# A change to a kernel

A Trainium2 kernel in raw Bass. Each change is traced through the code before it is run; then its result is given, and at the end why.

## The inputs

From the reference program:

~~~python
kernel_name = 'mk_vit_tower_cls_d1_tok_img768_r4_0b9cc5'
~~~

The reference program's inputs, by name, type and shape:

~~~text
x: float32 [16, 3, 96, 96]
cls_tok: float32 [1, 1, 192]
L0_tok_ln_gamma: float32 [3840]
L0_tok_ln_beta: float32 [3840]
L0_tok_W: float32 [192, 3840]
L0_tok_b: float32 [192]
L0_attn_wq: float32 [192, 192]
L0_attn_wk: float32 [192, 192]
L0_attn_wv: float32 [192, 192]
L0_attn_wo: float32 [192, 192]
L0_ffn_Wg: float32 [8, 192]
L0_ffn_bg: float32 [8]
L0_ffn_Wqkv: float32 [576, 192]
L0_ffn_bqkv: float32 [576]
L0_ffn_Wproj: float32 [192, 192]
L0_ffn_bproj: float32 [192]
L0_ffn_A: float32 [8, 16, 192]
L0_ffn_ba: float32 [8, 16]
L0_ffn_Bm: float32 [8, 576, 16]
L0_ffn_bb: float32 [8, 576]
~~~

## The kernel

This version passes the check below. Parts that the changes do not touch are left out, as marked.

~~~python
from contextlib import ExitStack
import concourse.bass as bass
from concourse import mybir
from concourse.alu_op_type import AluOpType as ALU
F32 = mybir.dt.float32
F32R = mybir.dt.float32r
BF16 = mybir.dt.bfloat16
U32 = mybir.dt.uint32
ACT = mybir.ActivationFunctionType
AX_X = mybir.AxisListType.X
P = 128
IMG = 16
CH = 3
GRID = 6
ROWS = 2 * GRID
WINS = GRID + 1
NPATCH = GRID * GRID
SEQ = NPATCH + 1
DIM = 192
HEADS = 12
HD = DIM // HEADS
EXP = 8
RANK = 16
TILES = IMG // 2
SLOT = 64
PDIM = 16 * 16 * 5 * CH
LN_EPS = 1e-5
LIN = DIM + EXP + 1
KB = DIM - P + EXP + 1
HALF = IMG // 2 * NPATCH
PAIR = 4 * HD
SMAX_SCALE = HD ** -0.5
C_ID = 0
C_SELW = C_ID + P
C_SELB = C_SELW + P
C_STACK = C_SELB + P
C_COS = C_STACK + 64
C_SIN = C_COS + HD
C_TOK = C_SIN + HD
C_NTOK = C_TOK + 1
C_ONE = C_NTOK + 1
C_W0 = C_ONE + 1
C_W1 = C_W0 + 1
C_SELS = C_W1 + 1
C_IOTA = C_SELS + 2
C_HALF = C_IOTA + EXP
C_MEAN = C_HALF + TILES
C_MASK = C_MEAN + 1
C_N = C_MASK + 6 * SEQ
L_QKV1 = 0
L_O1 = L_QKV1 + 2 * 3 * DIM
L_QKV2 = L_O1 + 2 * DIM
L_AR = L_QKV2 + 3 * 3 * DIM
L_P2 = L_AR + 2 * (P + EXP)
L_BAR = L_P2 + 2 * DIM
L_BP = L_BAR + P + EXP
L_N = L_BP + DIM
def vit_tower(nc, x, tokw, tokgb, lnb, cls, lw, con, out):
    with ExitStack() as ctx:
        def sb(name, shape, dt=F32):
            return ctx.enter_context(nc.sbuf_tensor(name, shape, dt))
        def sem(name):
            return ctx.enter_context(nc.semaphore(name))
# ... lines 64 to 74 left out
        cn = sb("cn", [P, C_N])
        mk = sb("mk", [P, P + 6 * SEQ], BF16)
        lws = sb("lws", [P, L_N])
        eT = sb("eT", [P, 2, TILES, P])
        rows = sb("rows", [P, DIM])
        wmean = sb("wmean", [P, DIM])
        stT = sb("stT", [P, TILES, P])
        bmrep = sb("bmrep", [P, DIM])
        st = sb("st", [P, 8, TILES])
        hid = sb("hid", [P, TILES, DIM])
# ... lines 85 to 87 left out
        xn = sb("xn", [P, 2, LIN + 7])
        xT = sb("xT", [P, 2, P])
        xwT = sb("xwT", [P, P])
        hwT = sb("hwT", [P, P])
        hal = sb("hal", [P, P + EXP])
# ... lines 93 to 97 left out
        qr = sb("qr", [P, 2, 24, 32])
        vs = sb("vs", [P, 2, HEADS, HD + 1])
        qT = sb("qT", [P, 2, 3, P])
        kT = sb("kT", [P, 2, 3, P])
        pr = sb("pr", [P, 6, 2, SLOT])
        mx = sb("mx", [P, HEADS])
        pT = sb("pT", [P, 6, 2, SLOT])
        rec = sb("rec", [P, 2, 6])
        on = sb("on", [P, 2, 6, HD])
        oT = sb("oT", [96, 2, P])
        pso = ctx.enter_context(nc.psum_tensor("pso", [P, 2, 512], F32))
        ppt = ctx.enter_context(nc.psum_tensor("ppt", [P, 2, 512], F32))
        bank = [pso[:, 0, :], pso[:, 1, :], ppt[:, 0, :], ppt[:, 1, :]]
        bank += [ctx.enter_context(nc.psum_tensor(f"bank{i}", [P, 512], F32)) for i in range(4, 8)]
        ident = cn[:, C_ID:C_ID + P]
        identb = mk[:, 0:P]
        maskb = mk[:, P:P + 6 * SEQ]
        d_x = [sem(f"d_x{c}") for c in range(CH)]
        d_w = [sem(f"d_w{c}") for c in range(CH)]
        d_gb, d_cn, d_misc, d_lw, d_out = sem("d_gb"), sem("d_cn"), sem("d_misc"), sem("d_lw"), sem("d_out")
# ... lines 118 to 129 left out
        v_rope = sem("v_rope")
        g_qr = sem("g_qr")
        g_bias = sem("g_bias")
        a_kt = sem("a_kt")
        a_qr = sem("a_qr")
        v_p = sem("v_p")
        v_on = sem("v_on")
        v_h = sem("v_h")
        v_lg = sem("v_lg")
# ... lines 139 to 142 left out
        a_eT = sem("a_eT")
        a_stT = sem("a_stT")
        a_xt = sem("a_xt")
        a_v = sem("a_v")
        a_qt = sem("a_qt")
        a_e = sem("a_e")
        a_pt = sem("a_pt")
        a_ot = sem("a_ot")
        a_re = sem("a_re")
        a_hw = sem("a_hw")
# ... lines 153 to 162 left out
        p_xt = sem("p_xt")
        p_qk = sem("p_qk")
        p_v = sem("p_v")
# ... lines 166 to 169 left out
        p_o = sem("p_o")
        p_ot = sem("p_ot")
        p_pr = sem("p_pr")
        p_ar = sem("p_ar")
        p_hw = sem("p_hw")
        block = ctx.enter_context(nc.Block())
        UNITS = 2 * TILES
        def gv(c):
            return gb[:, 10 * c:10 * c + 10, 0:1].to_broadcast([P, 10, DIM])
        @block.sync
        def _(sp):
            sp.dma_start(gb[:], tokgb).then_inc(d_gb, 16)
            for c in range(CH):
                sp.dma_start(win[:, c], tokw[:, c]).then_inc(d_w[c], 16)
            sp.dma_start(lws[:], lw).then_inc(d_lw, 16)
            for t in range(TILES):
                sp.wait_ge(v_h, TILES + t + 1)
                sp.dma_start(out[t], hid[:, t, :]).then_inc(d_out, 16)
            sp.wait_ge(d_out, 16 * TILES)
        @block.gpsimd
        def _(pool):
            nc.gpsimd.memset(qr[:], 0.0).then_inc(g_fill, 1)
            nc.gpsimd.memset(pr[:], 0.0).then_inc(g_fill, 1)
            nc.gpsimd.memset(pT[:], 1.0).then_inc(g_fill, 1)
            nc.gpsimd.memset(vs[:], 1.0).then_inc(g_fill, 1)
            nc.gpsimd.memset(xn[:], 1.0).then_inc(g_fill, 1)
            pool.wait_ge(d_cn, 16)
            nc.gpsimd.tensor_copy(mk[:, 0:P], cn[:, C_ID:C_ID + P])
            nc.gpsimd.tensor_copy(mk[:, P:P + 6 * SEQ], cn[:, C_MASK:C_N]).then_inc(g_fill, 1)
            pool.wait_ge(d_x[0], 16)
            pool.wait_ge(d_x[1], 16)
            nc.gpsimd.tensor_tensor(xsum[:], xin[:, 0], xin[:, 1], ALU.add).then_inc(g_sum, 1)
            pool.wait_ge(a_sq, 2)
            nc.gpsimd.tensor_tensor(xsq[:, 1], xsq[:, 0], xsq[:, 1], ALU.add).then_inc(g_sum, 1)
            pool.wait_ge(d_x[2], 16)
            pool.wait_ge(g_sum, 1)
            nc.gpsimd.tensor_tensor(xsum[:], xsum[:], xin[:, 2], ALU.add).then_inc(g_sum, 1)
            pool.wait_ge(a_sq, 3)
            pool.wait_ge(g_sum, 2)
            nc.gpsimd.tensor_tensor(xsq[:, 1], xsq[:, 1], xsq[:, 0], ALU.add).then_inc(g_sum, 1)
            pool.wait_ge(v_var, 1)
            nc.gpsimd.tensor_tensor(st[:, 3, :], st[:, 2, :], cn[:, C_HALF:C_HALF + TILES], ALU.pow).then_inc(g_rstd0, 1)
            def root(u):
                pool.wait_ge(v_mv, u + 1)
                if u >= 2:
                    pool.wait_ge(v_xn, u - 1)
                nc.gpsimd.tensor_tensor(mv[:, u % 2, 3:4], mv[:, u % 2, 2:3], cn[:, C_HALF:C_HALF + 1],
                                        ALU.pow).then_inc(g_rstd, 1)
            def rotate(u):
                h = HD // 2
                pool.wait_ge(v_rope, u + 1)
                if u >= 2:
                    pool.wait_ge(p_kt, u - 1)
                nc.gpsimd.tensor_tensor(qr[:, u % 2, :, 0:h], rc[:, :, 0:h], rs[:, :, h:HD], ALU.subtract)
                nc.gpsimd.tensor_tensor(qr[:, u % 2, :, h:HD], rc[:, :, h:HD], rs[:, :, 0:h], ALU.add).then_inc(g_qr, 1)
            def add_bias(u):
                pool.wait_ge(v_xn, u + 1)
                pool.wait_ge(d_lw, 16)
                nc.gpsimd.tensor_tensor(hid[:, u % TILES, :], hid[:, u % TILES, :], lws[:, L_BP:L_BP + DIM],
                                        ALU.add).then_inc(g_bias, 1)
            for u in range(UNITS):
                if u < TILES:
                    root(u)
                if u + 1 >= TILES and u + 1 < UNITS:
                    root(u + 1)
                    add_bias(u + 1)
                if u < TILES:
                    rotate(u)
        @block.scalar
        def _(act):
            for c in range(CH):
                act.dma_start(xin[:, c], x[:, c]).then_inc(d_x[c], 16)
                if c == 0:
                    act.dma_start(cn[:], con).then_inc(d_cn, 16)
            act.dma_start(brow[:], lnb).then_inc(d_misc, 16)
            act.dma_start(clsT[:], cls).then_inc(d_misc, 16)
            for c in range(CH):
                act.wait_ge(d_x[c], 16)
                nc.scalar.activation(xh[:, c], xin[:, c], ACT.Copy).then_inc(a_xh, 1)
                act.wait_ge(v_wg, c + 1)
                nc.scalar.activation(ws[:, c, :, 0:P], wg[:, c % 2, 0:8, 0:P], ACT.Copy)
                nc.scalar.activation(ws[:, c, :, 2 * P:2 * P + 64], wg[:, c % 2, 0:8, P:DIM], ACT.Copy).then_inc(a_wh, 1)
                if c == 2:
                    act.wait_ge(g_sum, 2)
                nc.scalar.activation(xsq[:, c % 2], xin[:, c], ACT.Square).then_inc(a_sq, 1)
            act.wait_ge(v_fill, 3)
            act.wait_ge(p_st, 1)
            for i in range(2):
                nc.scalar.activation(
                    stT[:, 4 * i:4 * i + 4, :].rearrange("p t (s q) -> p t s q", s=2)[:, :, :, 0:NPATCH],
                    bank[5 + i][:, 0:HALF].rearrange("p (t s q) -> p t s q", t=4, s=2), ACT.Copy).then_inc(a_stT, 1)
            act.wait_ge(p_emb, 1)
            for i in range(2):
                nc.scalar.activation(
                    eT[:, 0, 4 * i:4 * i + 4, :].rearrange("p t (s q) -> p t s q", s=2)[:, :, :, 0:NPATCH],
                    bank[i][:, 0:HALF].rearrange("p (t s q) -> p t s q", t=4, s=2), ACT.Copy).then_inc(a_eT, 1)
            def xt_evac(u):
                act.wait_ge(p_xt, u + 1)
                if u >= 1:
                    act.wait_ge(p_v, u)
                nc.scalar.activation(xT[0:64, 1, :], bank[5][0:64, P:2 * P], ACT.Copy)
                nc.scalar.activation(xT[:, 0, :], bank[5][:, 0:P], ACT.Copy).then_inc(a_xt, 1)
            def router_exp(u):
                act.wait_ge(v_lg, u - TILES + 1)
                nc.scalar.activation(rt[:, 2, :], rt[:, 1, :], ACT.Exp, accum_out=rt[:, 3, 0:1]).then_inc(a_re, 1)
            def hw_evac(u):
                act.wait_ge(p_hw, u - TILES + 1)
                nc.scalar.activation(xwT[0:KB, :], bank[5][0:KB, P:2 * P], ACT.Copy)
                nc.scalar.activation(hwT[:], bank[5][:, 0:P], ACT.Copy).then_inc(a_hw, 1)
            def qr_evac(u):
                act.wait_ge(p_qk, u + 1)
                act.wait_ge(p_kt, u - 1)
                nc.scalar.activation(qr[:, u % 2, :, 0:HD], bank[6][:, 0:2 * DIM].rearrange("p (g d) -> p g d", d=HD),
                                     ACT.Copy).then_inc(a_qr, 1)
            def v_evac(u):
                act.wait_ge(g_fill, 4)
                act.wait_ge(p_v, u + 1)
                if u >= 2:
                    act.wait_ge(p_o, u - 1)
                nc.scalar.activation(vs[:, u % 2, :, 0:HD],
                                     bank[7][:, 0:DIM].rearrange("p (h d) -> p h d", d=HD), ACT.Copy).then_inc(a_v, 1)
            def qkt_evac(u):
                act.wait_ge(p_qt, u + 1)
                if u >= 2:
                    act.wait_ge(p_s, u - 1)
                nc.scalar.activation(qT[:, u % 2].rearrange("p b t -> p (b t)"), bank[5][:, 0:3 * P],
                                     ACT.Copy).then_inc(a_qt, 1)
                act.wait_ge(p_kt, u + 1)
                nc.scalar.activation(kT[:, u % 2].rearrange("p b t -> p (b t)"), bank[6][:, 0:3 * P],
                                     ACT.Copy).then_inc(a_kt, 1)
            def exps(u):
                act.wait_ge(v_p, u + 1)
                nc.scalar.activation(pr[:, :, :, 0:SEQ], pr[:, :, :, 0:SEQ], ACT.Exp, scale=SMAX_SCALE).then_inc(a_e, 1)
            def pt_evac(u):
                act.wait_ge(g_fill, 3)
                act.wait_ge(p_pt, u + 1)
                if u >= 1:
                    act.wait_ge(p_o, u)
                nc.scalar.activation(pT[:].rearrange("p (y b) s q -> p y (b s) q", y=2)[:, :, :, 0:SEQ],
                                     ppt[:, :, 0:3 * P].rearrange("p y (g q) -> p y g q", q=SLOT)[:, :, :, 0:SEQ],
                                     ACT.Copy).then_inc(a_pt, 1)
            def ot_evac(u):
                act.wait_ge(p_ot, u + 1)
                nc.scalar.activation(oT[:].rearrange("p s (i q) -> p i s q", i=2),
                                     bank[4][0:96, 0:2 * P].rearrange("p (i s q) -> p i s q", i=2, s=2),
                                     ACT.Copy).then_inc(a_ot, 1)
            for u in range(UNITS + 2):
                a, b = u - 1, u - 2
                if b >= 0:
                    pt_evac(b)
                if TILES <= u < UNITS:
                    xt_evac(u)
                if 0 <= a < UNITS:
                    qkt_evac(a)
                if u < TILES:
                    xt_evac(u)
                if b >= 0:
                    ot_evac(b)
                if TILES <= u < UNITS:
                    router_exp(u)
                if TILES <= u < UNITS:
                    hw_evac(u)
                if 0 <= a < UNITS:
                    exps(a)
                if TILES <= u < UNITS:
                    qr_evac(u)
                if u < UNITS:
                    v_evac(u)
        @block.vector
        def _(dve):
            made = [0]
            def mark(ins):
                ins.then_inc(v_self, 1)
                made[0] += 1
                return made[0]
            def after(n):
                dve.wait_ge(v_self, n)
# ... lines 347 to 349 left out
            z = mark(nc.vector.memset(stT[:], 0.0))
            nc.vector.memset(eT[:], 0.0).then_inc(v_fill, 1)
            dve.wait_ge(d_gb, 16)
            for c in range(CH):
# ... lines 354 to 388 left out
            after(m)
            m = mark(nc.vector.tensor_tensor(st[:, 4, :], st[:, 0, :], st[:, 0, :], ALU.mult))
            after(m)
            m = mark(nc.vector.tensor_tensor(st[:, 5, :], st[:, 1, :], st[:, 4, :], ALU.subtract))
            after(m)
            nc.vector.tensor_scalar(st[:, 2, :], st[:, 5, :], 0.0, LN_EPS, ALU.max, ALU.add).then_inc(v_var, 1)
            dve.wait_ge(g_rstd0, 1)
            m = mark(nc.vector.tensor_scalar(st[:, 6, :], st[:, 3, :], cn[:, C_TOK:C_TOK + 1],
                                             cn[:, C_NTOK:C_NTOK + 1], ALU.mult, ALU.add))
            after(m)
            after(m_rep)
            def token(u):
                dve.wait_ge(p_ht, u + 1)
                m = mark(nc.vector.scalar_tensor_tensor(hid[:, u, :], bank[7][:, 0:DIM], st[:, 6, u:u + 1],
                                                        bmrep[:], ALU.mult, ALU.add))
                after(m)
            def stats(u):
                if u >= TILES:
                    dve.wait_ge(v_h, u - TILES + 1)
                m = mark(nc.vector.bn_stats(bns[:, u % 2, :], hid[:, u % TILES, :]))
                after(m)
                m = mark(nc.vector.bn_aggr(mv[:, u % 2, 0:2], bns[:, u % 2, :]))
                after(m)
                nc.vector.tensor_scalar(mv[:, u % 2, 2:3], mv[:, u % 2, 1:2], LN_EPS, None, ALU.add).then_inc(v_mv, 1)
            def normalise(u):
                if u == 0:
                    dve.wait_ge(g_fill, 5)
                dve.wait_ge(g_rstd, u + 1)
                if u >= 2:
                    dve.wait_ge(p_xt, u - 1)
                if u >= TILES + 2:
                    dve.wait_ge(p_hw, u - TILES - 1)
                nc.vector.tensor_scalar(xn[:, u % 2, 0:DIM], hid[:, u % TILES, :], mv[:, u % 2, 0:1],
                                        mv[:, u % 2, 3:4], ALU.subtract, ALU.mult).then_inc(v_xn, 1)
            def rope(u):
                if u == 0:
                    dve.wait_ge(g_fill, 1)
                else:
                    dve.wait_ge(g_qr, u)
                dve.wait_ge(p_qk, u + 1)
                src = bank[6][:, 0:2 * DIM].rearrange("p (g d) -> p g d", d=HD)
                cos = cn[:, C_COS:C_COS + HD].unsqueeze(1).to_broadcast([P, 24, HD])
                sin = cn[:, C_SIN:C_SIN + HD].unsqueeze(1).to_broadcast([P, 24, HD])
                nc.vector.tensor_tensor(rc, src, cos, ALU.mult)
                nc.vector.tensor_tensor(rs, src, sin, ALU.mult).then_inc(v_rope, 1)
            def softmax_shift(u):
                dve.wait_ge(g_fill, 2)
                dve.wait_ge(p_s, u + 1)
                if u >= 1:
                    dve.wait_ge(p_pt, u)
                s = pso[:, :, 0:6 * SEQ].rearrange("p y (g k) -> p y g k", k=SEQ)
                m = mark(nc.vector.tensor_reduce(mx[:].rearrange("p (y g) -> p y g", y=2), s, AX_X, ALU.max))
                after(m)
                nc.vector.tensor_tensor(
                    pr[:].rearrange("p (y b) i k -> p y (b i) k", y=2)[:, :, :, 0:SEQ], s,
                    mx[:].rearrange("p (y g) -> p y g", y=2).unsqueeze(3).to_broadcast([P, 2, 6, SEQ]),
                    ALU.subtract).then_inc(v_p, 1)
            def divide(u):
                dve.wait_ge(p_o, u + 1)
                o = pso[:, :, 0:6 * (HD + 1)].rearrange("p i (g d) -> p i g d", d=HD + 1)
                m = mark(nc.vector.reciprocal(rec[:].unsqueeze(3), o[:, :, :, HD:HD + 1]))
                if u >= 1:
                    dve.wait_ge(p_ot, u)
                after(m)
                nc.vector.tensor_tensor(on[:], o[:, :, :, 0:HD], rec[:].unsqueeze(3).to_broadcast([P, 2, 6, HD]),
                                        ALU.mult).then_inc(v_on, 1)
            def residual(u):
                t = u % TILES
                dve.wait_ge(p_pr, u + 1)
                if u >= TILES:
                    dve.wait_ge(g_bias, u - TILES + 1)
                nc.vector.tensor_tensor(hid[:, t, :], hid[:, t, :], bank[4][:, 2 * P:2 * P + DIM],
                                        ALU.add).then_inc(v_h, 1)
            def router(u):
                n = u - TILES
                b = u % 2
                lg = hal[:, P:P + EXP]
                iota = cn[:, C_IOTA:C_IOTA + EXP]
                dve.wait_ge(p_ar, n + 1)
                dve.wait_ge(d_lw, 16)
                m = mark(nc.vector.tensor_tensor(hal[:], bank[7][:, 0:P + EXP], lws[:, L_BAR:L_BAR + P + EXP], ALU.add))
                after(m)
                m = mark(nc.vector.max(rt[:, 0, :], lg))
                after(m)
                nc.vector.tensor_scalar(rt[:, 1, :], lg, rt[:, 0, 0:1], None, ALU.subtract).then_inc(v_lg, 1)
                m = mark(nc.vector.max_index(rti[:], rt[:, 0, :], lg))
                after(m)
                m = mark(nc.vector.tensor_copy(rt[:, 5, 0:2], rti[:, 0:2]))
                after(m)
                nc.vector.tensor_scalar(rt[:, 6, :], iota, rt[:, 5, 0:1], 2.0, ALU.is_equal, ALU.mult)
                m = mark(nc.vector.tensor_scalar(rt[:, 7, :], iota, rt[:, 5, 1:2], 2.0, ALU.is_equal, ALU.mult))
                dve.wait_ge(a_re, n + 1)
                mr = mark(nc.vector.reciprocal(rt[:, 3, 1:2], rt[:, 3, 0:1]))
                after(m)
                m = mark(nc.vector.tensor_tensor(rt[:, 4, :], rt[:, 6, :], rt[:, 7, :], ALU.add))
                after(m)
                m = mark(nc.vector.scalar_tensor_tensor(xn[:, b, DIM:DIM + EXP], rt[:, 2, :], rt[:, 3, 1:2], rt[:, 4, :],
                                                        ALU.mult, ALU.mult))
                after(m)
                nc.vector.tensor_tensor(hw[:].rearrange("p (e r) -> p e r", r=RANK),
                                        hal[:, 0:P].rearrange("p (e r) -> p e r", r=RANK),
                                        xn[:, b, DIM:DIM + EXP].unsqueeze(2).to_broadcast([P, EXP, RANK]),
                                        ALU.mult).then_inc(v_hw, 1)
            for u in range(UNITS + 2):
                a, b = u - 1, u - 2
                if u < TILES:
                    token(u)
                    stats(u)
                if b >= 0:
                    divide(b)
                if u < TILES:
                    normalise(u)
                if TILES <= u < UNITS:
                    router(u)
                if 0 <= a < UNITS:
                    softmax_shift(a)
                if b >= 0:
                    residual(b)
                if TILES <= u + 1 < UNITS:
                    stats(u + 1)
                if u < TILES:
                    rope(u)
                if TILES <= u + 1 < UNITS:
                    normalise(u + 1)
        @block.tensor
        def _(pe):
            xhv = xh[:].rearrange("p c (i r m) -> p c i r m", r=ROWS, m=WINS)
            xlv = xl[:].rearrange("p c (i r m) -> p c i r m", r=ROWS, m=WINS)
            def cells(a):
                i0, i1 = (1, GRID) if a == 0 else (0, GRID - 1) if a == 3 else (0, GRID)
                r0 = 2 * i0 - 1 + a
                return i0, i1, slice(r0, r0 + 2 * (i1 - i0) - 1, 2)
            def moving(v, a, half, ih):
                return v[:, 8 * ih:8 * ih + 8, cells(a)[2], half:half + GRID]
            def patches(b, a):
                i0, i1, _ = cells(a)
                return b[:, 0:HALF].rearrange("p (n i j) -> p n i j", i=GRID, j=GRID)[:, :, i0:i1, :]
            pe.wait_ge(v_fill, 1)
            pe.wait_ge(d_gb, 16)
            def row_sums(c):
                for k in range(10):
                    n = 10 * c + k
                    g = n % 4
                    mm = pe.matmul(bank[4][32 * g:32 * g + 2, 0:DIM], gb[:, n, :], win[:, c, k, :],
                                   start=(n < 4), stop=(n >= CH * 10 - 4), tile_position=(0, 32 * g))
                return mm
            for c in range(CH):
                pe.wait_ge(d_w[c], 16)
                mm = row_sums(c)
                if c == CH - 1:
                    mm.then_inc(p_rows, 1)
                pe.wait_ge(v_xl, c + 1)
                pe.wait_ge(v_wl, c + 1)
                order = [*range(8)] if c < CH - 1 else [4, 5, 6, 7, 0, 1, 2, 3]
                for k in order:
# ... lines 544 to 546 left out
                    for part, v, b0 in ((0, xhv, 0), (0, xlv, 0), (1, xhv, 0), (2, xhv, 2), (2, xlv, 2)):
                        for ih in range(2):
                            opens = first and v is xhv and part != 1
                            closes = last and ((part == 1) or (part == 2 and v is xlv))
                            mm = pe.matmul(patches(bank[b0 + ih], a), ws[:, c, k, part * P:(part + 1) * P],
                                           moving(v[:, c], a, half, ih), start=opens, stop=closes)
            mm.then_inc(p_emb, 1)
            pe.wait_ge(v_fill, 2)
            pe.wait_ge(d_cn, 16)
            pe.wait_ge(g_sum, 4)
            planes = [v.rearrange("p (i r m) -> p i r m", r=ROWS, m=WINS) for v in (xsum[:], xsq[:, 1])]
            for n, a in enumerate((1, 0, 3, 2)):
                for ih in range(2):
                    for g in range(4):
                        half = g % 2
                        w = C_ONE if a in (0, 3) else C_W0 + half
                        mm = pe.matmul(patches(bank[5 + ih][32 * g:32 * g + 1, :], a), cn[:, w:w + 1],
                                       moving(planes[g // 2], a, half, ih), start=(n == 0), stop=(n == 3),
                                       tile_position=(0, 32 * g))
            mm.then_inc(p_st, 1)
            pe.wait_ge(v_rows, 1)
            pe.wait_ge(d_misc, 32)
            pe.matmul(bank[4][:, 0:DIM], cn[:, C_SELW:C_SELW + P], rows[:], start=True, stop=True)
            pe.matmul(bank[4][:, DIM:2 * DIM], cn[:, C_SELB:C_SELB + P], rows[:], start=True, stop=False)
            pe.matmul(bank[4][:, DIM:2 * DIM], brow[:, DIM:DIM + P], brow[:, 0:DIM],
                      start=False, stop=True).then_inc(p_rep, 1)
            pe.wait_ge(a_stT, 2)
            for t in range(TILES):
                mm = pe.matmul(bank[6][:, 2 * t:2 * t + 2], stT[:, t, :], cn[:, C_SELS:C_SELS + 2], start=True, stop=True)
            mm.then_inc(p_sp, 1)
            pe.wait_ge(a_eT, 2)
            pe.wait_ge(v_eT, 2)
            pe.wait_ge(d_lw, 16)
            def embed_token(u):
                if u >= 1:
                    pe.wait_ge(a_v, u)
                pe.transpose(bank[7][:, 0:P], eT[:, 0, u, :], ident)
                pe.matmul(bank[7][:, P:DIM], eT[:, 1, u, :], cn[:, C_STACK:C_STACK + 64], start=False, stop=False,
                          skip_group_check=True)
                pe.matmul(bank[7][:, 0:DIM], stT[:, u, :], wmean[:], start=False, stop=True,
                          skip_group_check=True).then_inc(p_ht, 1)
            def x_transpose(u):
                pe.wait_ge(v_xn, u + 1)
                if u >= TILES:
                    pe.wait_ge(a_hw if u > TILES else a_qt, u - TILES if u > TILES else u - 1)
                elif u >= 1:
                    pe.wait_ge(a_qt, u)
                pe.transpose(bank[5][:, 0:P], xn[:, u % 2, 0:P], ident)
                pe.transpose(bank[5][0:64, P:2 * P], xn[:, u % 2, P:DIM], ident).then_inc(p_xt, 1)
            def qkv(u):
                if u < TILES:
                    pe.wait_ge(a_xt, u + 1)
                    w = lws[:, L_QKV1:L_O1].rearrange("p (k n) -> p k n", k=2)
                    parts = [(xT[:, 0, :], w[:, 0]), (xT[0:64, 1, :], w[0:64, 1])]
                else:
                    pe.wait_ge(a_hw, u - TILES + 1)
                    w = lws[:, L_QKV2:L_AR].rearrange("p (k n) -> p k n", k=3)
                    parts = [(xT[:, 0, :], w[:, 0]), (xwT[0:KB, :], w[0:KB, 1]), (hwT[:], w[:, 2])]
                if u >= 1:
                    pe.wait_ge(a_kt, u)
                for n, (l, r) in enumerate(parts):
                    mm = pe.matmul(bank[6][:, 0:2 * DIM], l, r[:, 0:2 * DIM], start=(n == 0), stop=(n == len(parts) - 1))
                mm.then_inc(p_qk, 1)
                for n, (l, r) in enumerate(parts):
                    mm = pe.matmul(bank[7][:, 0:DIM], l, r[:, 2 * DIM:3 * DIM], start=(n == 0), stop=(n == len(parts) - 1))
                mm.then_inc(p_v, 1)
            def low_rank(u):
                pe.wait_ge(a_xt, u + 1)
                pe.wait_ge(a_v, u)
                w = lws[:, L_AR:L_P2].rearrange("p (k n) -> p k n", k=2)
                pe.matmul(bank[7][:, 0:P + EXP], xT[:, 0, :], w[:, 0], start=True, stop=False)
                pe.matmul(bank[7][:, 0:P + EXP], xT[0:64, 1, :], w[0:64, 1], start=False, stop=True).then_inc(p_ar, 1)
            def hw_transpose(u):
                pe.wait_ge(v_hw, u - TILES + 1)
                pe.wait_ge(a_xt, u + 1)
                pe.transpose(bank[5][:, 0:P], hw[:], ident)
                pe.transpose(bank[5][0:KB, P:2 * P], xn[:, u % 2, P:LIN], ident).then_inc(p_hw, 1)
            def qk_transpose(u):
                if u < TILES:
                    pe.wait_ge(g_qr, u + 1)
                else:
                    pe.wait_ge(a_qr, u - TILES + 1)
                q = qr[:, u % 2].rearrange("p (k b g) d -> p k b (g d)", k=2, b=3)
                if u + 1 >= TILES:
                    pe.wait_ge(a_xt, min(u + 2, UNITS))
                for b in range(3):
                    mm = pe.transpose(bank[5][:, b * P:(b + 1) * P], q[:, 0, b, :], ident)
                mm.then_inc(p_qt, 1)
                for b in range(3):
                    mm = pe.transpose(bank[6][:, b * P:(b + 1) * P], q[:, 1, b, :], ident)
                mm.then_inc(p_kt, 1)
            def scores(u):
                pe.wait_ge(a_qt, u + 1)
                pe.wait_ge(a_kt, u + 1)
                if u >= 1:
                    pe.wait_ge(v_on, u)
                else:
                    pe.wait_ge(a_eT, 2)
                masked = u < TILES
                if masked:
                    pe.wait_ge(g_fill, 6)
                    for y in range(2):
                        pe.matmul(bank[y][:, 0:6 * SEQ], identb, maskb, start=True, stop=True,
                                  skip_group_check=True)
                for b in range(3):
                    for i in range(2):
                        for r in range(4):
                            y, s = r // 2, r % 2
                            col = (2 * b + i) * SEQ
                            mm = pe.matmul(bank[y][SLOT * s:SLOT * s + SLOT, col:col + SEQ],
                                           qT[32 * r:32 * r + HD, u % 2, b, SLOT * i:SLOT * i + SLOT],
                                           kT[32 * r:32 * r + HD, u % 2, b, SLOT * i:SLOT * i + SEQ],
                                           start=not masked, stop=True,
                                           tile_position=(32 * r, SLOT * s), skip_group_check=True)
                mm.then_inc(p_s, 1)
            def p_transpose(u):
                pe.wait_ge(a_e, u + 1)
                if u >= 1:
                    pe.wait_ge(a_pt, u)
                for g in range(6):
                    mm = pe.transpose(bank[2 + g // 3][:, (g % 3) * P:(g % 3) * P + P],
                                      pr[:, g].rearrange("p i k -> p (i k)"), ident)
                mm.then_inc(p_pt, 1)
            def attend(u):
                pe.wait_ge(a_pt, u + 1)
                pe.wait_ge(a_v, u + 1)
                pe.wait_ge(v_p, u + 1)
                for g in range(6):
                    y, b = g // 3, g % 3
                    for i in range(2):
                        for s in range(2):
                            h = 4 * b + 2 * y + s
                            mm = pe.matmul(bank[i][SLOT * s:SLOT * s + SLOT, g * (HD + 1):(g + 1) * (HD + 1)],
                                           pT[SLOT * i:SLOT * i + SEQ, g, s, :],
                                           vs[SLOT * i:SLOT * i + SEQ, u % 2, h, :],
                                           start=True, stop=True, tile_position=(SLOT * i, SLOT * s))
                mm.then_inc(p_o, 1)
            def o_transpose(u):
                pe.wait_ge(v_on, u + 1)
                if u >= 1:
                    pe.wait_ge(v_h, u)
                    pe.wait_ge(a_ot, u)
                for i in range(2):
                    mm = pe.transpose(bank[4][0:96, i * P:(i + 1) * P], on[:, i].rearrange("p g d -> p (g d)"), ident)
                mm.then_inc(p_ot, 1)
            def project(u):
                pe.wait_ge(a_ot, u + 1)
                at = L_O1 if u < TILES else L_P2
                for s in range(2):
                    mm = pe.matmul(bank[4][:, 2 * P:2 * P + DIM], oT[:, s, :], lws[0:96, at + s * DIM:at + (s + 1) * DIM],
                                   start=(s == 0), stop=(s == 1))
                mm.then_inc(p_pr, 1)
            for u in range(UNITS + 2):
                a, b = u - 1, u - 2
                if u < TILES:
                    embed_token(u)
                elif u < UNITS:
                    x_transpose(u)
                if b >= 0:
                    attend(b)
                if TILES <= u < UNITS:
                    low_rank(u)
                if 0 <= a < UNITS:
                    qk_transpose(a)
                if u < TILES:
                    x_transpose(u)
                if b >= 0:
                    o_transpose(b)
                if 0 <= a < UNITS:
                    scores(a)
                if b >= 0:
                    project(b)
                if TILES <= u < UNITS:
                    hw_transpose(u)
                if u < UNITS:
                    qkv(u)
                if 0 <= a < UNITS:
                    p_transpose(a)
def shape_constants():
    import numpy as np
    c = np.zeros((P, C_N), np.float32)
    tok = np.arange(P) % SLOT
    real = (tok < NPATCH).astype(np.float32)
    c[:, C_ID:C_ID + P] = np.eye(P)
    for g in range(4):
        c[32 * g, C_SELW:C_SELW + P] = 1
        c[32 * g + 1, C_SELB:C_SELB + P] = real
        c[32 * g, C_SELS + g // 2] = 1 / PDIM
    c[0, C_MEAN] = c[32, C_MEAN] = -1 / PDIM
    c[:, C_STACK:C_STACK + 64] = np.tile(np.eye(64), (2, 1))
    pos = np.where(tok < NPATCH, tok + 1, 0).astype(np.float32)
    freq = np.float32(10000.0) ** (-np.arange(0, HD, 2, dtype=np.float32) / HD)
    ang = (pos[:, None] * freq[None, :]).astype(np.float32)
    c[:, C_COS:C_COS + HD] = np.tile(np.cos(ang), (1, 2))
    c[:, C_SIN:C_SIN + HD] = np.tile(np.sin(ang), (1, 2))
    c[:, C_TOK], c[:, C_NTOK], c[:, C_ONE] = real, 1 - real, 1
    right = np.arange(P) >= 64
    c[:, C_W0], c[:, C_W1] = 1 + right, 2 - right
    c[:, C_IOTA:C_IOTA + EXP] = np.arange(EXP)
    c[:, C_HALF:C_HALF + TILES] = -0.5
    place = np.r_[np.arange(1, SEQ), 0]
    hidden = np.where(place[None, :] > place[:, None], np.float32(-1e30), np.float32(0))
    for s in range(2):
        c[SLOT * s:SLOT * s + SEQ, C_MASK:C_N] = np.tile(hidden, (1, 6))
    return c
def kernel(**inputs):
# ... lines 753 to 783 left out
    def put(at, w):
        n = w.shape[1]
        lw[:, at:at + n] = w[:P]
        lw[:w.shape[0] - P, at + n:at + 2 * n] = w[P:]
# ... lines 788 to 804 left out
    args = [nc.dram_tensor(k, v.shape, mybir.dt.from_np(v.dtype), kind="ExternalInput").ap() for k, v in arrays.items()]
    out = nc.dram_tensor("out", (TILES, P, DIM), F32, kind="ExternalOutput").ap()
# ... lines 807 to 811 left out
~~~

## The check

Each version is built for the chip and then run in the instruction-level simulator with its race detector on. The run must end, and the outputs must be finite and agree with the reference within bounds. A version can fail by a data race, a semaphore race, a deadlock, NaN or inf, wrong values, a read of memory that it has not written, or a refusal by the build. The simulator fills memory that was never written with NaN and refuses most reads of bytes that still belong to an earlier tile.

## Change 1, to the kernel above

~~~diff
--- before.py
+++ after.py
@@ -107,8 +107,10 @@
         oT = sb("oT", [96, 2, P])
         pso = ctx.enter_context(nc.psum_tensor("pso", [P, 2, 512], F32))
         ppt = ctx.enter_context(nc.psum_tensor("ppt", [P, 2, 512], F32))
-        bank = [pso[:, 0, :], pso[:, 1, :], ppt[:, 0, :], ppt[:, 1, :]]
-        bank += [ctx.enter_context(nc.psum_tensor(f"bank{i}", [P, 512], F32)) for i in range(4, 8)]
+        bank4 = ctx.enter_context(nc.psum_tensor("bank4", [P, 512], F32))
+        psk = ctx.enter_context(nc.psum_tensor("psk", [P, 2, 512], F32))
+        bank7 = ctx.enter_context(nc.psum_tensor("bank7", [P, 512], F32))
+        bank = [pso[:, 0, :], pso[:, 1, :], ppt[:, 0, :], ppt[:, 1, :], bank4, psk[:, 0, :], psk[:, 1, :], bank7]
         ident = cn[:, C_ID:C_ID + P]
         identb = mk[:, 0:P]
         maskb = mk[:, P:P + 6 * SEQ]
@@ -267,8 +269,8 @@
                 act.wait_ge(p_xt, u + 1)
                 if u >= 1:
                     act.wait_ge(p_v, u)
-                nc.scalar.activation(xT[0:64, 1, :], bank[5][0:64, P:2 * P], ACT.Copy)
-                nc.scalar.activation(xT[:, 0, :], bank[5][:, 0:P], ACT.Copy).then_inc(a_xt, 1)
+                nc.scalar.activation(xT[0:64, 1, :], bank[4][0:64, 3 * P:4 * P], ACT.Copy)
+                nc.scalar.activation(xT[:, 0, :], bank[4][:, 2 * P:3 * P], ACT.Copy).then_inc(a_xt, 1)
             def router_exp(u):
                 act.wait_ge(v_lg, u - TILES + 1)
                 nc.scalar.activation(rt[:, 2, :], rt[:, 1, :], ACT.Exp, accum_out=rt[:, 3, 0:1]).then_inc(a_re, 1)
@@ -285,7 +287,7 @@
                 act.wait_ge(g_fill, 4)
                 act.wait_ge(p_v, u + 1)
                 if u >= 2:
-                    act.wait_ge(p_o, u - 1)
+                    act.wait_ge(p_o, 2 * (u - 1))
                 nc.scalar.activation(vs[:, u % 2, :, 0:HD],
                                      bank[7][:, 0:DIM].rearrange("p (h d) -> p h d", d=HD), ACT.Copy).then_inc(a_v, 1)
             def qkt_evac(u):
@@ -304,7 +306,7 @@
                 act.wait_ge(g_fill, 3)
                 act.wait_ge(p_pt, u + 1)
                 if u >= 1:
-                    act.wait_ge(p_o, u)
+                    act.wait_ge(p_o, 2 * u)
                 nc.scalar.activation(pT[:].rearrange("p (y b) s q -> p y (b s) q", y=2)[:, :, :, 0:SEQ],
                                      ppt[:, :, 0:3 * P].rearrange("p y (g q) -> p y g q", q=SLOT)[:, :, :, 0:SEQ],
                                      ACT.Copy).then_inc(a_pt, 1)
@@ -315,22 +317,22 @@
                                      ACT.Copy).then_inc(a_ot, 1)
             for u in range(UNITS + 2):
                 a, b = u - 1, u - 2
-                if b >= 0:
-                    pt_evac(b)
                 if TILES <= u < UNITS:
                     xt_evac(u)
                 if 0 <= a < UNITS:
                     qkt_evac(a)
                 if u < TILES:
                     xt_evac(u)
+                if TILES <= u < UNITS:
+                    router_exp(u)
                 if b >= 0:
                     ot_evac(b)
-                if TILES <= u < UNITS:
-                    router_exp(u)
+                if 0 <= a < UNITS:
+                    exps(a)
                 if TILES <= u < UNITS:
                     hw_evac(u)
                 if 0 <= a < UNITS:
-                    exps(a)
+                    pt_evac(a)
                 if TILES <= u < UNITS:
                     qr_evac(u)
                 if u < UNITS:
@@ -399,7 +401,7 @@
             after(m_rep)
             def token(u):
                 dve.wait_ge(p_ht, u + 1)
-                m = mark(nc.vector.scalar_tensor_tensor(hid[:, u, :], bank[7][:, 0:DIM], st[:, 6, u:u + 1],
+                m = mark(nc.vector.scalar_tensor_tensor(hid[:, u, :], bank[4][:, 0:DIM], st[:, 6, u:u + 1],
                                                         bmrep[:], ALU.mult, ALU.add))
                 after(m)
             def stats(u):
@@ -444,8 +446,8 @@
                     mx[:].rearrange("p (y g) -> p y g", y=2).unsqueeze(3).to_broadcast([P, 2, 6, SEQ]),
                     ALU.subtract).then_inc(v_p, 1)
             def divide(u):
-                dve.wait_ge(p_o, u + 1)
-                o = pso[:, :, 0:6 * (HD + 1)].rearrange("p i (g d) -> p i g d", d=HD + 1)
+                dve.wait_ge(p_o, 2 * (u + 1))
+                o = psk[:, :, 3 * P:3 * P + 6 * (HD + 1)].rearrange("p i (g d) -> p i g d", d=HD + 1)
                 m = mark(nc.vector.reciprocal(rec[:].unsqueeze(3), o[:, :, :, HD:HD + 1]))
                 if u >= 1:
                     dve.wait_ge(p_ot, u)
@@ -494,21 +496,19 @@
                 if u < TILES:
                     token(u)
                     stats(u)
+                    normalise(u)
                 if b >= 0:
                     divide(b)
-                if u < TILES:
-                    normalise(u)
                 if TILES <= u < UNITS:
                     router(u)
                 if 0 <= a < UNITS:
                     softmax_shift(a)
+                if u < TILES:
+                    rope(u)
                 if b >= 0:
                     residual(b)
                 if TILES <= u + 1 < UNITS:
                     stats(u + 1)
-                if u < TILES:
-                    rope(u)
-                if TILES <= u + 1 < UNITS:
                     normalise(u + 1)
         @block.tensor
         def _(pe):
@@ -578,47 +578,56 @@
             pe.wait_ge(v_eT, 2)
             pe.wait_ge(d_lw, 16)
             def embed_token(u):
-                if u >= 1:
-                    pe.wait_ge(a_v, u)
-                pe.transpose(bank[7][:, 0:P], eT[:, 0, u, :], ident)
-                pe.matmul(bank[7][:, P:DIM], eT[:, 1, u, :], cn[:, C_STACK:C_STACK + 64], start=False, stop=False,
+                if u >= 3:
+                    pe.wait_ge(a_ot, u - 2)
+                pe.transpose(bank[4][:, 0:P], eT[:, 0, u, :], ident)
+                pe.matmul(bank[4][:, P:DIM], eT[:, 1, u, :], cn[:, C_STACK:C_STACK + 64], start=False, stop=False,
                           skip_group_check=True)
-                pe.matmul(bank[7][:, 0:DIM], stT[:, u, :], wmean[:], start=False, stop=True,
+                pe.matmul(bank[4][:, 0:DIM], stT[:, u, :], wmean[:], start=False, stop=True,
                           skip_group_check=True).then_inc(p_ht, 1)
             def x_transpose(u):
                 pe.wait_ge(v_xn, u + 1)
-                if u >= TILES:
-                    pe.wait_ge(a_hw if u > TILES else a_qt, u - TILES if u > TILES else u - 1)
-                elif u >= 1:
-                    pe.wait_ge(a_qt, u)
-                pe.transpose(bank[5][:, 0:P], xn[:, u % 2, 0:P], ident)
-                pe.transpose(bank[5][0:64, P:2 * P], xn[:, u % 2, P:DIM], ident).then_inc(p_xt, 1)
-            def qkv(u):
-                if u < TILES:
-                    pe.wait_ge(a_xt, u + 1)
-                    w = lws[:, L_QKV1:L_O1].rearrange("p (k n) -> p k n", k=2)
-                    parts = [(xT[:, 0, :], w[:, 0]), (xT[0:64, 1, :], w[0:64, 1])]
-                else:
-                    pe.wait_ge(a_hw, u - TILES + 1)
-                    w = lws[:, L_QKV2:L_AR].rearrange("p (k n) -> p k n", k=3)
-                    parts = [(xT[:, 0, :], w[:, 0]), (xwT[0:KB, :], w[0:KB, 1]), (hwT[:], w[:, 2])]
+                if u >= 3:
+                    pe.wait_ge(v_h, u - 2)
+                pe.transpose(bank[4][:, 2 * P:3 * P], xn[:, u % 2, 0:P], ident)
+                pe.transpose(bank[4][0:64, 3 * P:4 * P], xn[:, u % 2, P:DIM], ident).then_inc(p_xt, 1)
+            def qk_rotary(u):
+                w = lws[:, L_QKV1:L_O1].rearrange("p (k n) -> p k n", k=2)
+                pe.wait_ge(a_xt, u + 1)
                 if u >= 1:
                     pe.wait_ge(a_kt, u)
-                for n, (l, r) in enumerate(parts):
-                    mm = pe.matmul(bank[6][:, 0:2 * DIM], l, r[:, 0:2 * DIM], start=(n == 0), stop=(n == len(parts) - 1))
-                mm.then_inc(p_qk, 1)
-                for n, (l, r) in enumerate(parts):
-                    mm = pe.matmul(bank[7][:, 0:DIM], l, r[:, 2 * DIM:3 * DIM], start=(n == 0), stop=(n == len(parts) - 1))
-                mm.then_inc(p_v, 1)
+                pe.matmul(bank[6][:, 0:2 * DIM], xT[:, 0, :], w[:, 0, 0:2 * DIM], start=True, stop=False)
+                pe.matmul(bank[6][:, 0:2 * DIM], xT[0:64, 1, :], w[0:64, 1, 0:2 * DIM],
+                          start=False, stop=True).then_inc(p_qk, 1)
+            def values(u):
+                w = lws[:, L_QKV1:L_O1].rearrange("p (k n) -> p k n", k=2)
+                if u >= 1:
+                    pe.wait_ge(a_v, u)
+                pe.matmul(bank[7][:, 0:DIM], xT[:, 0, :], w[:, 0, 2 * DIM:3 * DIM], start=True, stop=False)
+                pe.matmul(bank[7][:, 0:DIM], xT[0:64, 1, :], w[0:64, 1, 2 * DIM:3 * DIM],
+                          start=False, stop=True).then_inc(p_v, 1)
             def low_rank(u):
                 pe.wait_ge(a_xt, u + 1)
                 pe.wait_ge(a_v, u)
                 w = lws[:, L_AR:L_P2].rearrange("p (k n) -> p k n", k=2)
                 pe.matmul(bank[7][:, 0:P + EXP], xT[:, 0, :], w[:, 0], start=True, stop=False)
                 pe.matmul(bank[7][:, 0:P + EXP], xT[0:64, 1, :], w[0:64, 1], start=False, stop=True).then_inc(p_ar, 1)
+            def qkv_direct(u):
+                w = lws[:, L_QKV2:L_QKV2 + 3 * DIM]
+                pe.wait_ge(a_kt, u)
+                pe.matmul(bank[6][:, 0:2 * DIM], xT[:, 0, :], w[:, 0:2 * DIM], start=True, stop=False)
+                pe.wait_ge(v_lg, u - TILES + 1)
+                pe.matmul(bank[7][:, 0:DIM], xT[:, 0, :], w[:, 2 * DIM:3 * DIM], start=True, stop=False)
+            def qkv_experts(u):
+                w = lws[:, L_QKV2:L_AR].rearrange("p (k n) -> p k n", k=3)
+                pe.wait_ge(a_hw, u - TILES + 1)
+                pe.matmul(bank[6][:, 0:2 * DIM], xwT[0:KB, :], w[0:KB, 1, 0:2 * DIM], start=False, stop=False)
+                pe.matmul(bank[6][:, 0:2 * DIM], hwT[:], w[:, 2, 0:2 * DIM], start=False, stop=True).then_inc(p_qk, 1)
+                pe.matmul(bank[7][:, 0:DIM], xwT[0:KB, :], w[0:KB, 1, 2 * DIM:3 * DIM], start=False, stop=False)
+                pe.matmul(bank[7][:, 0:DIM], hwT[:], w[:, 2, 2 * DIM:3 * DIM], start=False, stop=True).then_inc(p_v, 1)
             def hw_transpose(u):
                 pe.wait_ge(v_hw, u - TILES + 1)
-                pe.wait_ge(a_xt, u + 1)
+                pe.wait_ge(a_qt, u)
                 pe.transpose(bank[5][:, 0:P], hw[:], ident)
                 pe.transpose(bank[5][0:KB, P:2 * P], xn[:, u % 2, P:LIN], ident).then_inc(p_hw, 1)
             def qk_transpose(u):
@@ -627,8 +636,6 @@
                 else:
                     pe.wait_ge(a_qr, u - TILES + 1)
                 q = qr[:, u % 2].rearrange("p (k b g) d -> p k b (g d)", k=2, b=3)
-                if u + 1 >= TILES:
-                    pe.wait_ge(a_xt, min(u + 2, UNITS))
                 for b in range(3):
                     mm = pe.transpose(bank[5][:, b * P:(b + 1) * P], q[:, 0, b, :], ident)
                 mm.then_inc(p_qt, 1)
@@ -639,9 +646,7 @@
                 pe.wait_ge(a_qt, u + 1)
                 pe.wait_ge(a_kt, u + 1)
                 if u >= 1:
-                    pe.wait_ge(v_on, u)
-                else:
-                    pe.wait_ge(a_eT, 2)
+                    pe.wait_ge(v_p, u)
                 masked = u < TILES
                 if masked:
                     pe.wait_ge(g_fill, 6)
@@ -667,16 +672,18 @@
                     mm = pe.transpose(bank[2 + g // 3][:, (g % 3) * P:(g % 3) * P + P],
                                       pr[:, g].rearrange("p i k -> p (i k)"), ident)
                 mm.then_inc(p_pt, 1)
-            def attend(u):
+            def attend(u, y):
                 pe.wait_ge(a_pt, u + 1)
                 pe.wait_ge(a_v, u + 1)
-                pe.wait_ge(v_p, u + 1)
-                for g in range(6):
-                    y, b = g // 3, g % 3
+                if u >= 1:
+                    pe.wait_ge(v_on, u)
+                for b in range(3):
+                    g = 3 * y + b
                     for i in range(2):
                         for s in range(2):
                             h = 4 * b + 2 * y + s
-                            mm = pe.matmul(bank[i][SLOT * s:SLOT * s + SLOT, g * (HD + 1):(g + 1) * (HD + 1)],
+                            col = 3 * P + g * (HD + 1)
+                            mm = pe.matmul(bank[5 + i][SLOT * s:SLOT * s + SLOT, col:col + HD + 1],
                                            pT[SLOT * i:SLOT * i + SEQ, g, s, :],
                                            vs[SLOT * i:SLOT * i + SEQ, u % 2, h, :],
                                            start=True, stop=True, tile_position=(SLOT * i, SLOT * s))
@@ -684,13 +691,14 @@
             def o_transpose(u):
                 pe.wait_ge(v_on, u + 1)
                 if u >= 1:
-                    pe.wait_ge(v_h, u)
                     pe.wait_ge(a_ot, u)
                 for i in range(2):
                     mm = pe.transpose(bank[4][0:96, i * P:(i + 1) * P], on[:, i].rearrange("p g d -> p (g d)"), ident)
                 mm.then_inc(p_ot, 1)
             def project(u):
                 pe.wait_ge(a_ot, u + 1)
+                if u >= 1:
+                    pe.wait_ge(v_h, u)
                 at = L_O1 if u < TILES else L_P2
                 for s in range(2):
                     mm = pe.matmul(bank[4][:, 2 * P:2 * P + DIM], oT[:, s, :], lws[0:96, at + s * DIM:at + (s + 1) * DIM],
@@ -698,30 +706,39 @@
                 mm.then_inc(p_pr, 1)
             for u in range(UNITS + 2):
                 a, b = u - 1, u - 2
-                if u < TILES:
+                layer1, layer2 = u < TILES, TILES <= u < UNITS
+                if layer1:
                     embed_token(u)
-                elif u < UNITS:
+                if layer2:
                     x_transpose(u)
                 if b >= 0:
-                    attend(b)
-                if TILES <= u < UNITS:
-                    low_rank(u)
+                    attend(b, 0)
                 if 0 <= a < UNITS:
                     qk_transpose(a)
-                if u < TILES:
+                if b >= 0:
+                    attend(b, 1)
+                if layer1:
                     x_transpose(u)
-                if b >= 0:
-                    o_transpose(b)
+                if layer2:
+                    low_rank(u)
                 if 0 <= a < UNITS:
                     scores(a)
                 if b >= 0:
+                    o_transpose(b)
+                if layer1:
+                    qk_rotary(u)
+                if layer2:
+                    qkv_direct(u)
+                if b >= 0:
                     project(b)
-                if TILES <= u < UNITS:
+                if layer2:
                     hw_transpose(u)
-                if u < UNITS:
-                    qkv(u)
                 if 0 <= a < UNITS:
                     p_transpose(a)
+                if layer1:
+                    values(u)
+                if layer2:
+                    qkv_experts(u)
 def shape_constants():
     import numpy as np
     c = np.zeros((P, C_N), np.float32)
~~~

### Trace

1. The diff, hunk by hunk.
- PSUM: bank4, psk (banks 5 and 6 as one [P, 2, 512] tensor) and bank7 replace bank4 to bank7.
- ACT `xt_evac` reads bank 4, columns 256:512, instead of bank 5.
- `v_evac`, `pt_evac` and `divide` wait on doubled `p_o` counts.
- ACT order: `pt_evac(a)` moves into the iteration of `exps(a)`; `router_exp`, `ot_evac` and `hw_evac` shift.
- DVE: `token` reads bank 4; `divide` reads psk at columns 384:486; `normalise`, `rope` and `residual` are reordered.
- PE: `embed_token` and `x_transpose` write bank 4. `qkv` splits into `qk_rotary`, `values`, `qkv_direct` and `qkv_experts`. `attend` splits by y and writes banks 5 and 6. Waits change in `hw_transpose`, `qk_transpose`, `scores`, `o_transpose` and `project`. The PE loop is reordered.

2. Space and shape. PSUM holds 2+2+1+2+1 = 8 banks. `col = 3 * P + g * (HD + 1)` ends at 384+102 = 486, below 512. Each `attend` output stays in one bank, at start partition 0 or 64, which matches its column tile position. `x_transpose` ends at column 512. All readers of PSUM are ACT or DVE. These are legal.

3. `p_o` counts. Each `attend(u, y)` ends in one increment, so tile u completes at 2(u+1). `divide(0)` waits for 2, `pt_evac(1)` for 2 and `v_evac(2)` for 2; `divide(15)` waits for 32, the final total. No `p_o` wait keeps the old scale, and PE alone increments it.

4. Bank 4, columns 0:256. In the trips, its writers are `embed_token` (0:192) and `o_transpose` (0:256).
- Trip 0: does `embed_token(0)` overwrite the replicated rows before DVE copies them? The copies to wmean and bmrep are left out. Its third matmul reads wmean and the last wait before it is `v_eT` 2, so in the passing code wmean is written by then. The bmrep source, 192:384, is disjoint from 0:192, and `x_transpose(0)` waits for `v_xn` 1, which DVE reaches only after `after(m_rep)`.
- Trip 3: `embed_token(3)` waits for `a_ot` 1, the evacuation of `o_transpose(0)` issued in trip 2. `token(2)` had finished before `v_xn` 3, which `x_transpose(2)` awaited.
- Trip 3, `o_transpose(1)`: `v_xn` 4 was awaited by `x_transpose(3)`, so `token(3)` has read; `a_ot` 1 is awaited too. Bytes are ordered.

5. Bank 4, columns 256:512. `x_transpose(3)` waits for `v_h` 1, so `residual(0)` has read what trip 2 projected. `project(1)` in trip 3 follows `qk_rotary(3)`, which waited for `a_xt` 4. In trip 8, `low_rank(8)` waits for `a_xt` 9 before `project(6)`. In trip 15, `x_transpose(15)` waits for `v_h` 13, which is `residual(12)` from trip 14. This closes.

6. Banks 5 and 6. Columns 0:384 take q and k transposes, qk products and the hw transposes; 384:486 take `attend`.
- `qk_transpose(a)` overwrites the rope source after `g_qr` a+1, or the `qr_evac` source after `a_qr`. Its removed `a_xt` wait guarded x in bank 5, which no longer lives there.
- `hw_transpose(u)` waits for `a_qt` u, so `qkt_evac(u-1)` has read bank 5. The next `qk_transpose(u)` follows `qkv_experts(u)`, which waited for `a_hw`.
- `attend(u, y)` waits for `v_on` u, so `divide(u-1)` has read 384:486.

7. Accumulation bits, which a start clears over the whole bank and quadrants, as the Trainium skill's page on PSUM states. `qkv_direct(u)` opens bank 6 and bank 7; `qkv_experts(u)` adds later. Between them PE issues `project` (bank 4), `hw_transpose` (bank 5) and `p_transpose` (banks 2 and 3). Nothing touches 6 or 7. `embed_token`, `project` and the masked `scores` keep their groups contiguous. The `v_lg` wait before bank 7 opens follows the `hal` read. Sums are right.

8. SBUF reuse. xT is rewritten after `p_v` u, which now comes from `values` or the last expert matmul. hwT and xwT are rewritten after `p_hw`, which PE completes after the experts of the tile before. pT is rewritten after `p_o` 2a. pr is rewritten after `p_pt` a. xn's lower columns for tile u+1 wait for `p_xt` and `p_hw` of tile u-1. rc and rs wait for `g_qr`. `scores(u)` waits for `v_p` u, which suffices because banks 0 and 1 now hold scores only.

9. Deadlock, trip 3. PE passes `embed_token`, `attend(1,0)`, `qk_transpose(2)` (rotate(2) follows rope in DVE trip 2), `attend(1,1)` and `x_transpose(3)`. ACT does `qkt_evac(2)`, then `xt_evac(3)`. DVE does `divide(1)`, then `softmax_shift(2)` after `scores(2)`, then `rope(3)` after `qk_rotary(3)`, then `residual(1)`. All producers come earlier.
Trip 7: Pool runs root(7), root(8), add_bias(8), rotate(7). DVE gives rope(7), stats(8), normalise(8) without needing rotate(7). No cycle.
Trip 8: `low_rank(8)` → router → `router_exp`; `scores(7)` → softmax → `exps(7)`; `hw_transpose(8)` → `hw_evac(8)`; `p_transpose(7)` → `pt_evac(7)`; experts → `qr_evac(8)`, `v_evac(8)`. ACT's order agrees. Trips 16 and 17 only drain.

10. Can two engines meet in one bank at disjoint columns? Yes. `attend(b, 1)` writes bank 5 from column 435 right after `p_qt`, when ACT may read bank 5, columns 0:384. `attend(b, 0)` writes bank 6 while `rope(u-1)` may read it. `embed_token(u)` can meet `residual(u-3)` in bank 4, and `o_transpose(b)` can meet `xt_evac(u)`. The PSUM page calls such same-bank, same-quadrant overlap a collision on the chip. No printed wait orders these pairs. Whether the check reports overlap of disjoint bytes is not settled by the printed lines; if it does, it ends here as a bank conflict.

11. Weighing. Every byte range has an ordering wait, counts agree, groups stay intact and no cycle appears. The riskiest access by bytes is `x_transpose` over the projection's columns, closed by `pe.wait_ge(v_h, u - 2)`. The one open danger is the same-bank overlap of step 10, a serious one on the chip. The forecast leans narrowly to a pass, with a bank conflict as the alternative.

Verdict before the run: it passes the check (chance of passing: 60 in 100).

### Result

The version failed with a data race.

~~~text
PsumBankConflict: PSUM bank conflict (core 0): PE WRITE(psk) and the earlier DVE READ(psk) both use PSUM bank 6, partitions 0-31, and nothing orders them: the earlier instruction is DVE instruction #54 and engine PE is only synchronized with DVE instructions through #52.
Prior Instruction I-727 : DVE TensorTensor out=[dt.float32@win_set+384:[[5760, 128], [1, 384]]] in=[dt.float32@psk_set+512:[[1024, 128], [1, 384]], dt.float32@cn_set+464:[[726, 128], [0, 24], [1, 16]]] op=AluOpType.mult  update:S[v_rope]++1
Current Instruction I-1682 :  PE Matmult out=[dt.float32@psk_set+896:[[1024, 64], [1, 17]]] in=[dt.float32@vs_set+26112:[[408, 37], [1, 17]], dt.float32@pT_set+49152:[[768, 37], [1, 64]]] start_tensor_calc=True stop_tensor_calc=True tile_size=(64, 64) tile_position=(64, 0) 
~~~

## Trying a fix

Step 10 found it: PE's `attend` write at `psk_set+896`, bank 6 column 384, meets `rope`, DVE #54, while PE is synchronized through #52. Each bank needs waits; its sibling pairs, plus `o_transpose` against `residual` in trips 16 and 17, are mended too.

~~~diff
--- before.py
+++ after.py
@@ -580,5 +580,5 @@
             def embed_token(u):
                 if u >= 3:
-                    pe.wait_ge(a_ot, u - 2)
+                    pe.wait_ge(v_h, u - 2)
                 pe.transpose(bank[4][:, 0:P], eT[:, 0, u, :], ident)
                 pe.matmul(bank[4][:, P:DIM], eT[:, 1, u, :], cn[:, C_STACK:C_STACK + 64], start=False, stop=False,
@@ -674,4 +674,12 @@
                 mm.then_inc(p_pt, 1)
             def attend(u, y):
+                if u + 1 < UNITS:
+                    if y == 1:
+                        pe.wait_ge(a_qt, u + 2)
+                        pe.wait_ge(a_kt, u + 2)
+                    elif u + 1 < TILES:
+                        pe.wait_ge(g_qr, u + 2)
+                    else:
+                        pe.wait_ge(a_qr, u + 2 - TILES)
                 pe.wait_ge(a_pt, u + 1)
                 pe.wait_ge(a_v, u + 1)
@@ -691,5 +699,7 @@
             def o_transpose(u):
                 pe.wait_ge(v_on, u + 1)
-                if u >= 1:
+                pe.wait_ge(a_xt, min(u + 3, UNITS))
+                if u >= 1:
+                    pe.wait_ge(v_h, u)
                     pe.wait_ge(a_ot, u)
                 for i in range(2):
~~~

`g_qr` or `a_qr` closes bank 6 before the first half of `attend`; `a_qt` and `a_kt` close banks 5 and 6 before the second. `v_h` and `a_xt` order bank 4. Every awaited increment comes from an earlier trip or from work whose PE inputs precede the wait, so no cycle appears, and the counts stay within 8 or 16. A fault in a later trip that this one hid is the remaining risk; a pass is likely. Chance of passing: 88 in 100.

The patched version passed the check.

The pass confirms that the waits before `attend`, `embed_token` and `o_transpose` together close the reported pair and its siblings in the check; no hunk ran alone, and the patched version was not run on a chip.

It cures the fault and keeps the split and the new banks. It gives up the overlap of `attend(b, 1)` with `qkt_evac(a)`, and of `o_transpose` with `xt_evac`. The `v_h` waits in `o_transpose` and `project` are both redundant. `o_transpose(b)` first waits for `v_on` b+1, which comes from `divide(b)`, and DVE runs that after `residual(b-1)`. So `o_transpose` against `residual` was already ordered in trips 16 and 17, and the patch did not have to mend it.

## Why change 1 failed

The Trainium skill's PSUM page decides it: engines must be kept apart by bank and 32-partition quadrant, whatever the columns. It calls such overlap on a chip an error that corrupts reads, even at disjoint columns. How often the pair overlaps there is not run.

Before the change, `attend` wrote banks 0 and 1 after `pe.wait_ge(v_p, u + 1)`, so it shared no bank with `rope`.

The trace in hindsight. Step 10 found the pair and no wait that orders it, but then said that reporting disjoint bytes "is not settled". The PSUM page states the rule by bank and quadrant, so step 11 chose a pass against the trace's own evidence.

Step 6 closed banks 5 and 6 by columns alone, and steps 4 and 5 treated bank 4 the same way. Step 4 also names `v_eT` 2 as the last wait before `embed_token(0)`; the last is `d_lw` 16. Asking what PE last knew of DVE at `attend(0, 0)` would have given `v_p` 1, which precedes `rope(1)`.

The other pairs of step 10 are open by that rule too, though the first message hid them. `o_transpose(b)` against `xt_evac(u)` is open only in layer 1, because `low_rank` waits for `a_xt` first in layer 2. Step 10 missed three more. In layer 2 `attend(b, 0)` writes bank 6 while `qr_evac(u-1)` may read it, since `a_qr` is awaited in the `qk_transpose` that follows. `attend(b, 1)` also writes bank 6 while `qkt_evac(a)` may read it for kT. `divide(b)` can read banks 5 and 6 while `qkt_evac(a)` reads them, and the PSUM page counts reads against reads as a collision too. The patched version puts a wait before each of these writes; the waits for `a_qt` and `a_kt` also order `divide(b)`, which follows `attend(b, 1)`.

To carry over. When a change packs a matmul output into spare columns of a PSUM bank that DVE or ACT reads, require that a wait, or a chain of waits and one engine's own order, orders the accesses of every two engines to one bank and quadrant. Disjoint columns close nothing.
